# A change to a kernel

A Trainium2 kernel in raw Bass. Each change is traced through the code before it is run; then its result is given, and at the end why.

## The inputs

From the reference program:

~~~python
kernel_name = 'mk_adaln_d1_jaxref_r4_5ee368'
~~~

The reference program's inputs, by name, type and shape:

~~~text
L0_attn_x: float32 [4, 512, 512]
L0_attn_wq: float32 [512, 3072]
L0_attn_wkv_a: float32 [512, 192]
L0_attn_wkv_b: float32 [128, 4096]
L0_attn_wo: float32 [2048, 512]
L0_ffn_wa: float32 [512, 16]
L0_ffn_rg: float32 [16, 512, 256]
L0_ffn_rgb: float32 [16, 256]
L0_ffn_rw1: float32 [16, 512, 256]
L0_ffn_rb1: float32 [16, 256]
L0_ffn_rw2: float32 [16, 256, 512]
L0_ffn_rb2: float32 [16, 512]
L0_ffn_sg: float32 [2, 512, 256]
L0_ffn_sgb: float32 [2, 256]
L0_ffn_sw1: float32 [2, 512, 256]
L0_ffn_sb1: float32 [2, 256]
L0_ffn_sw2: float32 [2, 256, 512]
L0_ffn_sb2: float32 [2, 512]
L0_c: float32 [4, 512]
L0_wmod: float32 [512, 3072]
~~~

## The kernel

This version passes the check below. Parts that the changes do not touch are left out, as marked.

~~~python
from contextlib import ExitStack
import numpy as np
import concourse.bass as bass
from concourse import mybir
ALU = mybir.AluOpType
ACT = mybir.ActivationFunctionType
AX = mybir.AxisListType
F32 = mybir.dt.float32
F32R = mybir.dt.float32r
BF16 = mybir.dt.bfloat16
I32 = mybir.dt.int32
U32 = mybir.dt.uint32
B, S, D = 4, 512, 512
H, NOPE, ROPE, VD, LORA = 16, 128, 64, 128, 128
E, SH, F = 16, 2, 256
P = 128
DC = D // P
FC = F // P
TB = S // P
NT = B * TB
# ... lines 21 to 25 left out
TOP = 2
PB = P
NBLK = (B * S * TOP - E) // PB + E
NE = E + SH
VECS = 6
class Chain:
    def __init__(self, eng, sem, base=0):
        self.eng, self.sem, self.base, self.n = eng, sem, base, 0
    def after(self, ins):
        ins.then_inc(self.sem, 1)
        self.wait()
    def wait(self):
        self.n += 1
        self.eng.wait_ge(self.sem, self.base + self.n)
class Kernel:
# ... lines 41 to 45 left out
        self.mod_d = d("mod_d", [B, VECS * D], F32)
# ... lines 47 to 63 left out
    def ps(self, name, shape, dt, ctx):
        return ctx.enter_context(self.nc.psum_tensor(name, shape, dt))
    def sem(self, name):
        self.sems.append(self.nc.alloc_semaphore(name=name))
        return self.sems[-1]
# ... lines 69 to 73 left out
def split3(nc, out, pairs):
    last = None
    for n, (sh, sl, mh, ml) in enumerate(pairs):
        nc.tensor.matmul(out, sh, mh, start=n == 0, stop=False)
        nc.tensor.matmul(out, sh, ml, start=False, stop=False)
        last = nc.tensor.matmul(out, sl, mh, start=False, stop=n == len(pairs) - 1)
    return last
class Front:
# ... lines 82 to 93 left out
    def stats(self, nc, dve, b, x, seen):
        ch = Chain(dve, self.dch, b * (2 * TB))
# ... lines 96 to 99 left out
        dve.wait_ge(ch.sem, ch.base + ch.n)
        dve.sem_inc(self.step_v, 1)
# ... lines 102 to 104 left out
        dve.wait_ge(ch.sem, ch.base + ch.n)
# ... lines 106 to 114 left out
class Batch:
# ... lines 116 to 128 left out
        self.K = K
# ... lines 130 to 135 left out
    def raw(self, sp, b, e, q, shared):
# ... lines 137 to 141 left out
        for n, src in enumerate((ins["L0_ffn_" + g_][one, row, :], ins["L0_ffn_" + w_][one, row, :],
                                 ins["L0_ffn_" + d_][one, f_, o:o + D // 2])):
            sp.dma_start(self.rw[:, b, n * F:(n + 1) * F], src.rearrange("a p f -> (a p) f")).then_inc(self.raw_in[b], 16)
# ... lines 145 to 166 left out
def stage_front(K, N, X, A, W, modcol):
    nc = K.nc
    NQ = H * ROPE
    NC = LORA + ROPE
# ... lines 171 to 173 left out
    FEW = B - 1
# ... lines 175 to 180 left out
    with ExitStack() as ctx:
# ... lines 182 to 209 left out
        h_hi, h_full, h_lo = K.sem("p_h_hi"), K.sem("p_h_full"), K.sem("p_h_lo")
# ... lines 211 to 228 left out
        def sync(sp):
            def load_x(b):
                sp.dma_start(xs[b % 2][:, :, :], K.ins["L0_attn_x"][batch(b)].rearrange("(t p) n -> p t n", p=P)).then_inc(X.x_in[b % 2], 16)
# ... lines 232 to 249 left out
            def store_h(b):
                sp.wait_ge(h_hi, b * DC + DC)
                sp.wait_ge(h_lo, b * DC + DC)
# ... lines 253 to 266 left out
            def store_mod(v):
                sp.wait_ge(mod_ok, v - 1)
                sp.dma_start(K.mod_d[:, v * D:(v + 1) * D], W.mrow[:, v % 2]).then_inc(mod_out[v % 2], 16)
# ... lines 270 to 282 left out
            sp.dma_start(N.rows[:, :, :], K.ins["c_rope"].rearrange("a p n -> p a n")).then_inc(t_in, 16)
# ... lines 284 to 352 left out
        def scalar(act):
# ... lines 354 to 365 left out
            def take(h):
                act.wait_ge(tr, h + 1)
                nc.scalar.activation(W.wqT[:, :], pw, ACT.Copy).then_inc(ev, 1)
                nc.scalar.activation(W.kvT[:, :], pm[:, 0:KVD], ACT.Copy).then_inc(ev, 1)
# ... lines 370 to 389 left out
            for u in range(2):
                act.sem_inc(out_h[u], 16)
                act.sem_inc(out_q[u], 16)
            act.sem_inc(out_k, KST)
            act.sem_inc(out_c, 16)
# ... lines 395 to 398 left out
            for e in range(2):
                part = wcst[:, :, LORA + e:NC:2]
                for i in range(2):
                    o = P + (e * 2 + i) * HALF
                    nc.scalar.activation(wc[:, :, 0, o:o + HALF], part, ACT.Copy).then_inc(w_hi, 1)
# ... lines 404 to 439 left out
        def vector(dve):
# ... lines 441 to 448 left out
            def h_whole_low(b, c):
                v = b % 2
                dve.wait_ge(h_hi, b * DC + c + 1)
                nc.vector.tensor_scalar(hf[:, c % 2], px[:, c % 2], mc[:, v, 1, c:c + 1], mc[:, v, 0, c:c + 1],
                                        ALU.mult, ALU.add).then_inc(h_full, 1)
                dve.wait_ge(h_full, b * DC + c + 1)
                nc.vector.tensor_tensor(hT[v][:, c, 1], hf[:, c % 2], hT[v][:, c, 0].bitcast(F32), ALU.subtract).then_inc(h_lo, 1)
            def low(h):
# ... lines 457 to 461 left out
            def mod_row(v):
# ... lines 463 to 477 left out
                dve.sem_inc(mod_ok, 1)
# ... lines 479 to 481 left out
            def rope_key(b):
# ... lines 483 to 486 left out
                nc.vector.tensor_tensor(qc[0:ROPE, 1, 0], pc[ROPE:P, 1], tab[ROPE:P, 3], ALU.mult).then_inc(k_rd, 1)
# ... lines 488 to 496 left out
            def rotate(b, g):
                dve.wait_ge(qp, b * NG + g + 1)
                dve.wait_ge(rot, b * NG + g + 1)
                src = pq[:, g % 2 if b == FEW else 0]
# ... lines 501 to 503 left out
            dve.sem_inc(q_rd, 2)
            for credit in (r_lo, k_rd, rot):
                dve.sem_inc(credit, 1)
            dve.wait_ge(silu, 1)
            nc.vector.tensor_tensor(csg, csg, cs, ALU.mult).then_inc(silu, 1)
# ... lines 509 to 516 left out
            for e in range(2):
                part = wcst[:, :, LORA + e:NC:2]
# ... lines 519 to 563 left out
        def tensor(pe):
# ... lines 565 to 636 left out
            for b in range(FEW):
                pe.wait_ge(h_lo, b * DC + DC)
# ... lines 639 to 660 left out
            pe.wait_ge(h_lo, b * DC + DC)
# ... lines 662 to 672 left out
class SecondNorm:
    def __init__(self, K, ctx):
        self.K = K
# ... lines 676 to 680 left out
        self.rows = sb("n_rows", [P, 4, D], F32)
        self.b2 = sb("n_b2", [P, D], F32)
# ... lines 683 to 693 left out
    def prepare(self, pool):
        nc, ins = self.K.nc, self.K.ins["L0_ffn_sb2"]
        self.chain = Chain(pool, self.pch)
        nc.gpsimd.memset(self.acc[:, :, :], 0.0).then_inc(self.acc_used, 1)
        self.chain.after(nc.gpsimd.memset(self.half[:, :], -0.5))
        for e in range(SH):
            pool.dma_start(self.t[:, e], ins[e:e + 1, :].broadcast_to([P, D])).then_inc(self.loaded, 16)
        pool.wait_ge(self.loaded, 16 * SH)
        self.chain.after(nc.gpsimd.tensor_tensor(self.b2[:, :], self.t[:, 0], self.t[:, 1], ALU.add))
    def load(self, pool, b):
        K = self.K
        pool.dma_start(self.x[:, :, :], K.ins["L0_attn_x"][b].rearrange("(t p) n -> p t n", p=P)).then_inc(self.loaded, 16)
        pool.dma_start(self.rows[:, :, :].rearrange("p v n -> p (v n)"),
                       K.mod_d[b:b + 1, 2 * D:6 * D].broadcast_to([P, 4 * D])).then_inc(self.loaded, 16)
    def steps(self, pool, b):
        K, nc, tt = self.K, self.K.nc, self.K.nc.gpsimd.tensor_tensor
        ch = self.chain
        x, t, h = self.x, self.t, self.h
        def tiles(out, a, b_, op, sem):
            for i in range(TB):
                ins = tt(out[:, i:i + 1], a[:, i:i + 1], b_(i), op)
                if sem is ch.sem:
                    ins.then_inc(sem, 1)
                    ch.n += 1
            if sem is ch.sem:
                pool.wait_ge(ch.sem, ch.base + ch.n)
# ... lines 720 to 723 left out
        tiles(t, self.acc, row(0), ALU.mult, ch.sem)
# ... lines 725 to 728 left out
        for i in range(TB):
            nc.gpsimd.tensor_scalar(self.h[:, i], self.x[:, i], self.mv[:, i, 0:1], self.rs[:, i:i + 1],
                                    ALU.subtract, ALU.mult).then_inc(ch.sem, 1)
            ch.n += 1
        pool.wait_ge(ch.sem, ch.base + ch.n)
        tiles(h, h, row(2), ALU.mult, ch.sem)
        tiles(h, h, row(1), ALU.add, ch.sem)
        pool.dma_start(K.h2_d[b * S:(b + 1) * S].rearrange("(t p) n -> p t n", p=P), h[:, :, :]).then_inc(self.h2_out, 16)
        tiles(t, h, lambda i: self.b2[:, :].unsqueeze(1).broadcast_to([P, 1, D]), ALU.add, ch.sem)
        tiles(t, t, row(3), ALU.mult, ch.sem)
        tiles(x, x, tile_of(t), ALU.add, ch.sem)
    def last_share(self, dve, i):
        if i == 0:
            dve.wait_ge(self.loaded, 16 * SH + 32 * B)
        self.K.nc.vector.tensor_tensor(self.acc[:, i], self.acc[:, i], self.rows[:, 0], ALU.mult)
    def last_sums(self, dve, freed):
# ... lines 745 to 747 left out
        dve.sem_inc(freed, 1)
    def last_stats(self, i):
        self.K.nc.vector.bn_stats(self.st[:, i], self.x[:, i]).then_inc(self.dch, 1)
    def last_var(self, dve):
        dve.wait_ge(self.dch, 2 * TB)
        dve.sem_inc(self.step, 1)
# ... lines 754 to 760 left out
    def last_scaled(self, dve, h):
        dve.wait_ge(self.rstd_ok, 1)
        for i in range(TB):
            self.K.nc.vector.tensor_scalar(h[:, i], self.x[:, i], self.mv[:, i, 0:1], self.rs[:, i:i + 1],
                                           ALU.subtract, ALU.mult).then_inc(self.dch, 1)
    def last_modulated(self, dve, h, v, op, n, done=None):
        for i in range(TB):
            dve.wait_ge(self.dch, n * TB + i + 1)
            ins = self.K.nc.vector.tensor_tensor(h[:, i], h[:, i], self.rows[:, v], op).then_inc(self.dch, 1)
# ... lines 770 to 787 stand in the diff
        self.K.nc.vector.bn_stats(self.st[:, i], self.x[:, i]).then_inc(self.dch, 1)
    def stats(self, dve, n):
        nc = self.K.nc
        dve.wait_ge(self.dch, n * (2 * TB) + TB)
        dve.sem_inc(self.step, 1)
# ... lines 793 to 796 left out
def stage_attention(K, N, X, A, front, rotated, mask_z):
# ... lines 798 to 804 left out
    with ExitStack() as ctx:
# ... lines 806 to 881 left out
        with nc.Block() as block:
# ... lines 883 to 952 left out
            def _(pool):
# ... lines 954 to 972 left out
                pool.sem_inc(landed_h, 1)
                pool.wait_ge(b_in[1], 32)
                pool.sem_inc(landed, 1)
                for b in range(1, B):
# ... lines 977 to 983 left out
                    pool.sem_inc(landed_c, 1)
                    if b + 1 < B:
                        pool.wait_ge(h_in[(b + 1) % 2], 16 * (b // 2 + 1))
                        pool.sem_inc(landed_h, 1)
                        pool.wait_ge(b_in[(b + 1) % 2], 32 * (b // 2 + 1))
                        pool.sem_inc(landed, 1)
                    pool.wait_ge(ac, b * (PAIRS * TB) + TB)
                    pool.wait_ge(N.loaded, 16 * SH + 32 * b)
# ... lines 992 to 997 left out
                pool.wait_ge(N.loaded, 16 * SH + 32 * B)
            @block.scalar
            def _(act):
# ... lines 1001 to 1017 left out
                def p_high(g):
                    for k, (src, dst, _) in enumerate(groups):
                        act.wait_ge(pt, g * 3 + k + 1)
                        nc.scalar.activation(pT[:, 0, dst], src, ACT.Copy).then_inc(p_hi, 1)
# ... lines 1022 to 1044 left out
                for b in range(2):
                    act.sem_inc(ws_out[b], 32)
# ... lines 1047 to 1051 left out
            def _(dve):
                dve.sem_inc(p_lo, 1)
                front_vector(dve)
                for landed_ in (landed_h, landed, landed_c):
                    dve.sem_inc(landed_, 1)
                dve.sem_inc(o_lo, 1)
                dve.sem_inc(ac, TB)
                dve.wait_ge(mask_z, 2)
                def softmax(g, between):
                    for i in range(TB):
                        dve.wait_ge(sc, g * 4 + max(i + 1, 2))
                        dve.sem_inc(step_d, 1)
# ... lines 1064 to 1070 left out
                def q_low(g):
                    dve.wait_ge(q_hi, g + 1)
                    nc.vector.scalar_tensor_tensor(out=qT[:, 1], in0=psX[:, :], scalar=SCALE, in1=qT[:, 0].bitcast(F32),
                                                   op0=ALU.mult, op1=ALU.subtract).then_inc(q_lo, 1)
# ... lines 1075 to 1077 left out
                def p_low(g):
                    for k, (src, dst, _) in enumerate(groups):
                        dve.wait_ge(p_hi, g * 3 + k + 1)
                        nc.vector.tensor_tensor(pT[:, 1, dst], src, pT[:, 0, dst].bitcast(F32), ALU.subtract).then_inc(p_lo, 1)
# ... lines 1082 to 1084 left out
                def add_out(n, t, src=psZ[:, :]):
# ... lines 1086 to 1089 left out
                    nc.vector.tensor_tensor(acc[:, t], src, acc[:, t], ALU.add).then_inc(ac, 1)
# ... lines 1091 to 1121 left out
            def _(pe):
# ... lines 1123 to 1189 left out
                pe.sem_inc(ot, 1)
# ... lines 1191 to 1196 left out
def stage_ffn(K, N, w1):
    nc = K.nc
    NU = SH * FC
    LAST = B - 1
    RS = 3
    XS = 4
    NA = 8
    NG = 8
    NS = E + E * E + NBLK + P
    NK = NBLK + 1
    JL = NBLK // XS
    with ExitStack() as ctx:
        sb = lambda n, s, d, c=ctx: K.sb(n, s, d, c)
        w2 = sb("s_w2", [P, SH, FC, 2, D], F32R)
# ... lines 1211 to 1213 left out
        yT = ring2[:, 1:RS].rearrange("p r f s n -> p (r f) s n")
# ... lines 1215 to 1217 left out
        gbr = sb("s_gb", [P, D], F32)
# ... lines 1219 to 1222 left out
            hx = sb("s_hx", [P, 2, TB, D], F32, own)
# ... lines 1224 to 1243 left out
        nb, first, base = sb("s_nb", [P, E], F32), sb("s_first", [P, E], F32), sb("s_base", [P, E], F32)
        bef = sb("s_bef", [P, 2, NBLK], F32)
        bt = N.acc
        h3 = N.h
# ... lines 1248 to 1253 left out
        tt = free[:, 5 * NT * E:5 * NT * E + E * E].rearrange("p (e f) -> p e f", f=E)
# ... lines 1255 to 1258 left out
        rk, low, high = (by_tile(flat_of(n)) for n in range(3))
        rki = by_tile(flat_of(3)).bitcast(I32)
        own = flat_of(4)
        ids = flat_of(5)[:, 0:NT]
        hots = free[:, NT * E:3 * NT * E].rearrange("p (n e) -> p n e", e=E)
        prod = free[:, 3 * NT * E:5 * NT * E].rearrange("p (n e) -> p n e", e=E)
        spots = hx[:, :, :, :].rearrange("p s t n -> p (s t n)").bitcast(F32R).rearrange("p (m n) -> p m n", n=P)
        takes = ring2[:, 0].rearrange("p f s n -> p (f s n)")[:, 0:TOP * NT * NK].rearrange("p (m n) -> p m n", n=NK)
# ... lines 1267 to 1270 left out
        before = small[:, E:E + E * E].rearrange("p (e f) -> p e f", f=E)
        blk, blk1 = (small[:, E + E * E:E + E * E + n] for n in (NBLK, NK))
        line = small[:, NS - P:NS]
        gb4 = N.h
# ... lines 1275 to 1278 left out
        early, end_ = slice(0, LAST * TB), slice(LAST * TB, NT)
        pg = K.ps("s_pg", [P, 2, 2, S], F32, ctx)
        po = K.ps("s_po", [P, 2, D], F32, ctx)
        px = K.ps("s_px", [P, S], F32, ctx)
        pl = K.ps("s_pl", [P, S], F32, ctx)
        pr, pn = pl[:, NT * E:2 * NT * E], pl[:, 0:E]
        py = pl[:, 0:FC * PB]
        pgf = pg[:, :, :, :].rearrange("p a b n -> p (a b) n")
        final = {LAST: [po[:, 0], po[:, 1], px[:, :], pl[:, :]], 2: [pg[:, 0, 0], pg[:, 0, 1], pg[:, 1, 0], pg[:, 1, 1]]}
        sem = lambda n: K.sem("s_" + n)
        many = lambda n, c: [K.sem(f"s_{n}{i}") for i in range(c)]
        hx_in, sw1_in, sw2_in, wa_in = many("hx_in", 2), [K.shared_in, sem("sw1_in1")], many("sw2_in", SH), sem("wa_in")
        gb_in, bt_in, bt_out, c_in, br_in = sem("gb_in"), sem("bt_in"), sem("bt_out"), sem("c_in"), sem("br_in")
        h3_ok, acc_free, base3 = sem("h3_ok"), sem("acc_free"), sem("base3")
        bias_t, bias_ok, wa_hi, wa_ok = sem("bias_t"), sem("bias_ok"), sem("wa_hi"), sem("wa_ok")
        x_t, h_hi, h_lo = sem("x_t"), sem("h_hi"), sem("h_lo")
        lg, lt_ok, lg_t, wa_zero = sem("lg"), sem("lt_ok"), sem("lg_t"), sem("wa_zero")
        gate, up, ge, y_ok, y_hi, y_lo = sem("gate"), sem("up"), sem("ge"), sem("y_ok"), sem("y_hi"), sem("y_lo")
        sh_o, so_ok, base_ok = sem("sh_o"), sem("so_ok"), sem("base_ok")
        dch, sig, mb_ok, ranks, zero = sem("dch"), sem("sig"), sem("mb_ok"), sem("ranks"), sem("zero")
        rk_ok, spots_ok, takes_ok, taken, token_ok = sem("rk_ok"), sem("spots_ok"), sem("takes_ok"), sem("taken"), sem("token_ok")
        tab_ok, h3_out = sem("tab_ok"), sem("h3_out")
        pre1_in, pre2_in, rw1_in, rw2_in = many("pre1_in", RS), many("pre2_in", RS), many("rw1_in", RS), many("rw2_in", RS)
        landed1, landed2 = sem("landed1"), sem("landed2")
        x_in, tr, x_hi, x_lo = many("x_in", XS), sem("tr"), sem("x_hi"), sem("x_lo")
        bs_zero, bs_hi, bs_ok, oh_ok = sem("bs_zero"), sem("bs_hi"), sem("bs_ok"), sem("oh_ok")
        fo, eg, em, et, e_hi, e_lo = sem("fo"), sem("eg"), sem("em"), sem("et"), sem("e_hi"), sem("e_lo")
        step_e, step_p = sem("step_e"), sem("step_p")
        oo, yo_ok, y_out = sem("oo"), sem("yo_ok"), many("y_out", 2)
        r_in, s_in, g4_in = many("r_in", NT), {0: sem("s_in0"), 2: sem("s_in2")}, sem("g4_in")
# ... lines 1309 to 1312 left out
        spot = lambda c, b: po[:, 1] if b in (1, 2) and c % 2 else (px[:, :] if b else pgf[:, c])
        def blocks(eng, step):
            for u in range(XS):
                step(0, u)
            with eng.Fori(1, JL - 1) as j:
                for u in range(XS):
                    step(j, u)
            for j in (JL - 1, JL):
                for u in range(XS):
                    if j * XS + u < NBLK:
                        step(j, u)
        def left(j, u, n):
# ... lines 1325 to 1331 stand in the diff
                def rows(b, s):
                    sp.dma_start(hx[:, s], K.h2_d[b * S:(b + 1) * S].rearrange("(t p) n -> p t n", p=P)).then_inc(hx_in[s], 16)
                def weights(dst1, dst2, e, s1, s2):
                    if dst1 is not None:
                        sp.dma_start(dst1.rearrange("p c s n -> p (c s n)").bitcast(F32),
                                     K.w1s_d[e].rearrange("p c s n -> p (c s n)")).then_inc(s1, 16)
                    if dst2 is not None:
# ... lines 1339 to 1342 left out
                def gbs(b):
                    sp.dma_start(gbr[:, :], K.mod_d[b:b + 1, 5 * D:6 * D].broadcast_to([P, D])).then_inc(gb_in, 16)
# ... lines 1345 to 1349 left out
                sp.dma_start(bst[0:SH], K.ins["L0_ffn_sgb"]).then_inc(wa_in, 16)
                sp.dma_start(bst[SH:2 * SH], K.ins["L0_ffn_sb1"]).then_inc(wa_in, 16)
                rows(2, 0)
                weights(w1[:, 1], None, E + 1, sw1_in[1], None)
                sp.dma_start(small, K.ins["c_small"].broadcast_to([P, NS])).then_inc(c_in, 16)
# ... lines 1355 to 1361 left out
                sp.wait_ge(h_lo, LAST * DC)
# ... lines 1363 to 1365 left out
                sp.dma_start(K.h2_d[LAST * S:B * S].rearrange("(t p) n -> p t n", p=P), h3[:, :, :]).then_inc(h3_out, 16)
# ... lines 1367 to 1370 left out
                sp.wait_ge(up, NU)
# ... lines 1372 to 1378 left out
                sp.wait_ge(up, 2 * NU)
                weights(ring1[:, 1], None, 1, pre1_in[1], None)
                sp.wait_ge(taken, 1)
                weights(None, ring2[:, 0], 0, None, pre2_in[0])
                sp.wait_ge(pre1_in[0], 16)
                sp.sem_inc(landed1, 1)
                sp.wait_ge(pre2_in[0], 16)
                sp.sem_inc(landed2, 1)
                sp.wait_ge(sh_o, 2 * TB)
                for e in (1, 2):
                    weights(None, ring2[:, e], e, None, pre2_in[e])
                for e in (1, 2):
                    sp.wait_ge(pre1_in[e], 16)
# ... lines 1392 to 1400 stand in the diff
                    sp.sem_inc(step_p, 1)
                    sp.dma_start(ring1[:, s].rearrange("p c s n -> p (c s n)").bitcast(F32),
                                 K.w1s_d[bass.ds(e, 1)].rearrange("a p c s n -> (a p) (c s n)")).then_inc(rw1_in[s], 16)
                    sp.dma_start(ring2[:, s].rearrange("p f s n -> p (f s n)").bitcast(F32),
                                 K.w2s_d[bass.ds(e, 1)].rearrange("a p f s n -> (a p) (f s n)")).then_inc(rw2_in[s], 16)
                    sp.wait_ge(rw1_in[s], i * 16)
                    sp.sem_inc(landed1, 1)
                    sp.wait_ge(rw2_in[s], i * 16)
                    sp.sem_inc(landed2, 1)
                with sp.Fori(1, E // RS) as i:
                    for s in range(RS):
# ... lines 1412 to 1417 stand in the diff
                             K.h2T_d.rearrange("p c s n -> p (c s n)")).then_inc(late_in, 16)
                sp.wait_ge(tr, NBLK)
                sp.dma_start(total[0][:, :, :], K.sum_d[0].rearrange("t p n -> p t n")).then_inc(s_in[0], 16)
# ... lines 1421 to 1427 left out
                for i in range(NA):
                    sp.wait_ge(o_out[i], 16 * (NT // NA))
            @block.gpsimd
            def _(pool):
                N.chain = Chain(pool, N.pch)
                nc.gpsimd.memset(ones[:, :], 1.0).then_inc(zero, 1)
                N.last_rstd(pool)
                def spots_of(b):
                    for k in range(TOP):
                        for n in range(b * TB, b * TB + TB):
                            m = nc.gpsimd.tensor_scalar(spots[:, k * NT + n], line, low[:, k, n:n + 1], ids[:, n:n + 1],
                                                        ALU.is_equal, ALU.mult)
                    m.then_inc(spots_ok, 1)
                pool.wait_ge(rk_ok, 1)
# ... lines 1442 to 1449 stand in the diff
                                            ).then_inc(x_in[k % XS], 16)
                def store(k):
                    pool.wait_ge(yo_ok, k + 1)
                    pool.dma_start(K.y_d[k * PB:(k + 1) * PB, :], yo[:, k % 2]).then_inc(y_out[k % 2], 16)
                pool.wait_ge(token_ok, 1)
                pool.wait_ge(tab_ok, 1)
# ... lines 1456 to 1465 stand in the diff
                        load_x(k + XS)
                    if k:
                        store(k - 1)
# ... lines 1469 to 1471 left out
                for i, t in enumerate(turns):
# ... lines 1473 to 1476 left out
                    for k in range(TOP):
# ... lines 1478 to 1481 left out
            def _(act):
# ... lines 1483 to 1485 left out
                def logits(b):
                    act.wait_ge(lg, b + 1)
                    src = px if b == LAST else po[:, 0]
                    nc.scalar.activation(lt[:, :], src[0:2 * E, :], ACT.Copy).then_inc(lt_ok, 1)
                def gelu(b, m):
                    n = place_of[b] * NU + m
                    act.wait_ge(gate, n + 1)
                    if m >= 2 or place_of[b] == B - 1:
                        act.wait_ge(y_lo, n - 1)
                    elif b:
                        act.wait_ge(base_ok, place_of[b] * TB - 1 + m)
                    nc.scalar.activation(ys[:, m % 2], pg[:, m % 2, 0], ACT.Gelu, bias=bT[:, m % FC, m // FC:m // FC + 1]).then_inc(ge, 1)
                def y_high(b, m):
                    act.wait_ge(y_ok, place_of[b] * NU + m + 1)
                    nc.scalar.activation(yT[:, m, 0], ys[:, m % 2], ACT.Copy).then_inc(y_hi, 1)
                def affinity(g, part):
                    act.wait_ge(lg_t, (LAST, B)[g])
# ... lines 1503 to 1534 left out
                def one_hot(k, u):
                    nc.scalar.activation(oh[:, u], sel[:, bass.ds(k, 1)].broadcast_to([P, P]), ACT.Copy).then_inc(oh_ok, 1)
# ... lines 1537 to 1544 left out
                act.wait_ge(tab_ok, 1)
# ... lines 1546 to 1548 left out
                def step(j, u):
# ... lines 1550 to 1559 left out
                    nc.scalar.activation(y2[:, u % 2], pg[:, u % 2, 0, 0:F], ACT.Gelu).then_inc(eg, 1)
# ... lines 1561 to 1563 left out
                    nc.scalar.activation(eT[:, u % 2, 0], py.rearrange("p (f n) -> p f n", f=FC), ACT.Copy).then_inc(e_hi, 1)
                blocks(act, step)
                def scaled(i):
                    t = turns[i]
                    act.wait_ge(r_in[t], 32)
                    if i >= NA:
                        act.wait_ge(o_out[i % NA], 16)
                    nc.scalar.activation(at[:, i % NA], got[i % NG][:, i % (NG // 2) * TOP], ACT.Copy, scale=wt[:, 0, t:t + 1]).then_inc(a_ok, 1)
                act.wait_ge(oo, NBLK)
                for m in range(NU):
                    gelu(LAST, m)
# ... lines 1575 to 1589 stand in the diff
                over = lambda a, part: a[:, part].unsqueeze(2).broadcast_to([P, wide_of(part), E])
                under = lambda a, part: a.unsqueeze(1).broadcast_to([P, wide_of(part), E])
                tt_, v = nc.vector.tensor_tensor, nc.vector
                ch = Chain(dve, dch)
                def h_low(b, c):
                    dve.wait_ge(h_hi, turn(c, b) + 1)
                    tt_(hT[:, b, c, 1], spot(c, b), hT[:, b, c, 0].bitcast(F32), ALU.subtract).then_inc(h_lo, 1)
                def times(b, m):
                    n = place_of[b] * NU + m
                    dve.wait_ge(up, n + 1)
                    dve.wait_ge(ge, n + 1)
                    v.scalar_tensor_tensor(out=ys[:, m % 2], in0=pg[:, m % 2, 1], scalar=bT[:, m % FC, SH + m // FC:SH + m // FC + 1],
                                           in1=ys[:, m % 2], op0=ALU.add, op1=ALU.mult).then_inc(y_ok, 1)
                def y_low(b, m):
                    dve.wait_ge(y_hi, place_of[b] * NU + m + 1)
                    tt_(yT[:, m, 1], ys[:, m % 2], yT[:, m, 0].bitcast(F32), ALU.subtract).then_inc(y_lo, 1)
                def update(b, t):
                    n = b * TB + t
                    if t == 0:
                        dve.wait_ge(bt_in, 16 * b + 16)
                        dve.wait_ge(gb_in, 16 * b + 16)
                    dve.wait_ge(sh_o, n + 1)
                    tt_(ys[:, t % 2], po[:, t % 2], gbr[:, :], ALU.mult).then_inc(so_ok, 1)
                    dve.wait_ge(so_ok, n + 1)
# ... lines 1614 to 1618 left out
                def best(m, hot, g, part):
# ... lines 1620 to 1630 left out
                    else:
                        tt_(mb[:, part], oh1[:, part], oh2[:, part], ALU.add).then_inc(mb_ok, 1)
                def ranked(g, part):
                    dve.wait_ge(ranks, 2 * g + 1)
                    for k, hot in enumerate((oh1, oh2)):
                        ch.after(tt_(t1[:, part], pr[:, part.start * E:part.stop * E].rearrange("p (t e) -> p t e", e=E),
                                     hot[:, part], ALU.mult))
                        ch.after(v.tensor_reduce(rk[:, k, part], t1[:, part], AX.X, ALU.add))
                    ch.after(v.tensor_copy(rki[:, :, part], rk[:, :, part]))
                    ch.after(v.tensor_scalar(rki[:, :, part], rki[:, :, part], PB.bit_length() - 1, None, ALU.logical_shift_right))
                    ch.after(v.tensor_copy(high[:, :, part], rki[:, :, part]))
                    ch.after(v.scalar_tensor_tensor(out=low[:, :, part], in0=high[:, :, part], scalar=-float(PB),
                                                    in1=rk[:, :, part], op0=ALU.mult, op1=ALU.add))
                    dve.sem_inc(rk_ok, 1)
                def counts():
# ... lines 1646 to 1648 left out
                    ch.after(tt_(tt, before, nb[:, :].unsqueeze(1).broadcast_to([P, E, E]), ALU.mult))
                    ch.after(v.tensor_reduce(first[:, :], tt, AX.X, ALU.add))
                def blocks_of():
                    ch.after(tt_(prod, hots, first[:, :].unsqueeze(1).broadcast_to([P, TOP * NT, E]), ALU.mult))
                    ch.after(v.tensor_reduce(own, prod, AX.X, ALU.add))
                    ch.after(tt_(own, own, flat_of(2), ALU.add))
                    for k in range(TOP):
# ... lines 1656 to 1661 stand in the diff
                def shares():
                    ch.after(v.scalar_tensor_tensor(out=pos[:, :, :], in0=by_tile(own), scalar=float(PB), in1=low,
                                                    op0=ALU.mult, op1=ALU.add))
                    ch.after(tt_(mt[:, :], m1[:, :], m2[:, :], ALU.add))
                    ch.after(v.reciprocal(mt[:, :], mt[:, :]))
                    ch.after(tt_(wt[:, 0], m1[:, :], mt[:, :], ALU.mult))
                    ch.after(tt_(wt[:, 1], m2[:, :], mt[:, :], ALU.mult))
                    ch.after(v.tensor_copy(lead[:, :], first[:, :]))
                    ch.after(tt_(first[:, :], first[:, :], nb[:, :], ALU.add))
                    ch.after(tt_(cmp, first[:, :].unsqueeze(1).broadcast_to([P, NBLK, E]),
                                 blk.unsqueeze(2).broadcast_to([P, NBLK, E]), ALU.is_le))
                def tables():
# ... lines 1674 to 1683 left out
                    dve.sem_inc(tab_ok, 1)
# ... lines 1685 to 1694 left out
                v.tensor_copy(bT[:, :, :], po[:, 0, 0:FC * 2 * SH].rearrange("p (f a) -> p f a", f=FC)).then_inc(bias_ok, 1)
# ... lines 1696 to 1708 left out
                h_low(2, 1)
                times(0, 1)
                y_low(0, 1)
                h_low(2, 2)
                h_low(2, 3)
                N.last_modulated(dve, h3, 2, ALU.mult, 3)
                times(0, 2)
                y_low(0, 2)
                N.last_modulated(dve, h3, 1, ALU.add, 4, h3_ok)
                constants_()
                times(0, 3)
# ... lines 1720 to 1734 stand in the diff
                best(m2, oh2, 1, end_)
                times(1, 1)
                y_low(1, 1)
# ... lines 1738 to 1743 stand in the diff
                tables()
                times(1, 3)
                y_low(1, 3)
                tokens()
# ... lines 1748 to 1752 left out
                def rows(k, j, u):
# ... lines 1754 to 1756 left out
                    v.tensor_copy(yo[:, u % 2], po[:, u % 2]).then_inc(yo_ok, 1)
# ... lines 1758 to 1765 left out
                def step(j, u):
                    k = j * XS + u
                    if left(j, u, 1):
                        x_low(k + 1, u + 1)
                    dve.wait_ge(eg, k + 1)
                    tt_(y2[:, u % 2], pg[:, u % 2, 0, F:2 * F], y2[:, u % 2], ALU.mult).then_inc(em, 1)
                    if past(j, u, 1):
                        rows(k - 1, (j * 2 + (u - 1) // 2) * 16, u + 1)
# ... lines 1774 to 1779 stand in the diff
                def combine(its, shared=False):
                    n = done[0]
                    for i in its:
                        t = turns[i]
                        dve.wait_ge(a_ok, i + 1)
                        v.scalar_tensor_tensor(out=at[:, i % NA], in0=got[i % NG][:, i % (NG // 2) * TOP + 1], scalar=wt[:, 1, t:t + 1],
                                               in1=at[:, i % NA], op0=ALU.mult, op1=ALU.add).then_inc(cch, 1)
                    for k, i in enumerate(its):
                        dve.wait_ge(cch, n + k + 1)
                        tt_(at[:, i % NA], at[:, i % NA], gb4[:, turns[i] // TB], ALU.mult).then_inc(cch, 1)
                    for k, i in enumerate(its):
                        b, t = turns[i] // TB, turns[i] % TB
                        dve.wait_ge(cch, n + len(its) + k + 1)
                        if b in s_in:
                            dve.wait_ge(s_in[b], 16)
                        tt_(at[:, i % NA], at[:, i % NA], total[b][:, t], ALU.add).then_inc(cch if shared else o_ok, 1)
                    done[0] = n + (3 if shared else 2) * len(its)
                def finish(its):
                    n = done[0]
                    for i in its:
                        b, t = turns[i] // TB, turns[i] % TB
                        dve.wait_ge(sh_o, place_of[b] * TB + t + 1)
                        dve.wait_ge(cch, n)
                        tt_(total[b][:, t], final[b][t], gb4[:, b], ALU.mult).then_inc(cch, 1)
                    for k, i in enumerate(its):
                        b, t = turns[i] // TB, turns[i] % TB
                        dve.wait_ge(cch, n + k + 1)
                        tt_(at[:, i % NA], at[:, i % NA], total[b][:, t], ALU.add).then_inc(o_ok, 1)
                    done[0] = n + len(its)
                dve.wait_ge(g4_in, 16 * B)
                dve.wait_ge(base3, 1)
                for m in range(NU):
# ... lines 1812 to 1828 stand in the diff
            def _(pe):
                def x_trans(b, c):
                    n = turn(c, b)
                    if n >= 6:
                        pe.wait_ge(h_lo, n if b == LAST and c else n - 1)
                    src = N.h if b in (0, LAST) else hx[:, b % 2]
                    for t in range(TB):
                        m = nc.tensor.transpose(spot(c, b)[:, t * P:(t + 1) * P], src[:, t, c * P:(c + 1) * P], K.ident[:, :])
                    m.then_inc(x_t, 1)
                def router(b):
                    pe.wait_ge(h_lo, turn(DC - 1, b) + 1)
                    if b:
                        pe.wait_ge(lt_ok, b)
# ... lines 1842 to 1846 left out
                def by_token(b):
                    pe.wait_ge(lt_ok, b + 1)
                    for t in range(TB):
                        o = (b * TB + t) * E
                        m = nc.tensor.matmul(pl[:, o:o + E], lt[:, t * P:(t + 1) * P], two[:, :], start=True, stop=True)
                    m.then_inc(lg_t, 1)
                def first_(b, m, a, done):
                    n = place_of[b] * NU + m
                    e, f = m // FC, m % FC
                    h = late if b == 2 else hT[:, b]
                    if a == 0 and n >= 2:
# ... lines 1858 to 1876 stand in the diff
                def part(b, t, ms, dst=None):
                    for m in ms:
                        q = slice(t * P, (t + 1) * P)
                        o, y, w = po[:, t % 2] if dst is None else dst, yT[:, m, :, q], w2[:, m // FC, m % FC]
                        nc.tensor.matmul(o, y[:, 0], w[:, 0], start=m == 0, stop=False)
# ... lines 1882 to 1893 stand in the diff
                def closing(b):
                    n = place_of[b] * NU
                    if b == LAST:
                        pe.wait_ge(yo_ok, NBLK)
                        pe.wait_ge(e_lo, NBLK)
                    for t in range(2):
                        if b == 2:
                            pe.wait_ge(y_ok, n + 3)
                        if t == 0:
                            pe.wait_ge(y_lo, n + NU - 1)
                        part(b, t, range(NU - 1), final[b][t])
                    pe.wait_ge(y_lo, n + NU)
                    for t in range(2):
                        part(b, t, [NU - 1], final[b][t]).then_inc(sh_o, 1)
                    if b == 2:
                        pe.wait_ge(y_ok, n + NU)
                    for t in range(2, TB):
                        part(b, t, range(NU), final[b][t]).then_inc(sh_o, 1)
# ... lines 1912 to 1930 left out
                for m in range(2):
# ... lines 1932 to 1941 left out
                    first_(0, m, 1, up)
# ... lines 1943 to 1946 left out
                first_(0, 2, 0, gate)
                router(0)
                first_(0, 2, 1, up)
                by_token(0)
                router(1)
                first_(0, 3, 0, gate)
# ... lines 1953 to 1989 stand in the diff
                        pe.wait_ge(x_lo, k)
                    for c in range(DC):
                        m = nc.tensor.transpose(px[:, c * P:(c + 1) * P], xg[:, u % XS, c * P:(c + 1) * P], K.ident[:, :])
# ... lines 1993 to 1997 left out
                def gated(k, u, e, s):
# ... lines 1999 to 2011 left out
                    nc.tensor.matmul(pg[:, u % 2, 0], oh[:, u], bs[:, 0], start=False, stop=True).then_inc(fo, 1)
                    return ahead
                def out(k, u, e, s):
# ... lines 2015 to 2021 left out
                    nc.tensor.matmul(po[:, u % 2], oh[:, u], bs[:, 1], start=False, stop=True).then_inc(oo, 1)
                def step(k, e, s, old):
                    j, u = k // XS, k % XS
                    if k + 1 < NBLK:
                        trans(k + 1, (k + 1) // XS, (k + 1) % XS)
# ... lines 2027 to 2029 left out
                    if k == 1:
                        pe.wait_ge(so_ok, 2 * TB)
                    if k:
                        out(k - 1, (k - 1) % XS, *old)
                    pe.wait_ge(em, k + 1)
                    for f in range(FC):
# ... lines 2036 to 2042 stand in the diff
                        now, old = (expert(0), place(0)), None
                    second(1, t)
                    if t == 2:
                        pe.wait_ge(tab_ok, 1)
                        trans(0, 0, 0)
                pe.wait_ge(bs_ok, 1)
                pe.wait_ge(y_ok, 2 * NU)
# ... lines 2050 to 2063 left out
def program(nc, ins, out):
    with ExitStack() as ctx:
        K = Kernel(nc, ctx, ins, out)
        K_N = ExitStack()
        with K_N:
            N = SecondNorm(K, K_N)
# ... lines 2070 to 2072 left out
            K.rows_in, K.shared_in = nc.alloc_semaphore(name="x_rows_in"), nc.alloc_semaphore(name="x_shared_in")
# ... lines 2074 to 2109 left out
~~~

## The check

Each version is built for the chip and then run in the instruction-level simulator with its race detector on. The run must end, and the outputs must be finite and agree with the reference within bounds. A version can fail by a data race, a semaphore race, a deadlock, NaN or inf, wrong values, a read of memory that it has not written, or a refusal by the build. The simulator fills memory that was never written with NaN and refuses most reads of bytes that still belong to an earlier tile.

## Change 1, to the kernel above

~~~diff
--- before.py
+++ after.py
@@ -770,18 +770,11 @@
         if done is not None:
             dve.wait_ge(self.dch, (n + 2) * TB)
             dve.sem_inc(done, 1)
-    def last_base(self, pool, h, done):
-        tt, ch = self.K.nc.gpsimd.tensor_tensor, self.chain
-        for src, op in ((self.b2, ALU.add), (self.rows[:, 3], ALU.mult)):
-            for i in range(TB):
-                tt(h[:, i], h[:, i], src[:, :], op).then_inc(ch.sem, 1)
-                ch.n += 1
-            pool.wait_ge(ch.sem, ch.base + ch.n)
-        for i in range(TB):
-            tt(self.x[:, i], self.x[:, i], h[:, i], ALU.add).then_inc(ch.sem, 1)
-            ch.n += 1
-        pool.wait_ge(ch.sem, ch.base + ch.n)
-        pool.sem_inc(done, 1)
+    def last_base(self, ch, h, gate, i):
+        tt = self.K.nc.vector.tensor_tensor
+        ch.after(tt(h[:, i], h[:, i], self.b2[:, :], ALU.add))
+        ch.after(tt(h[:, i], h[:, i], gate[:, :], ALU.mult))
+        ch.after(tt(self.x[:, i], self.x[:, i], h[:, i], ALU.add))
     def stats_of(self, dve, n, i):
         if i == 0:
             dve.wait_ge(self.x1_ok, n + 1)
@@ -1325,7 +1318,7 @@
             return not isinstance(j, int) or j * XS + u + n < NBLK
         def past(j, u, n):
             return not isinstance(j, int) or j * XS + u >= n
-        tiles_m = {LAST: [[], [], [0], [1, 2]], 2: [[8], [9], [10], [11, 12]]}
+        tiles_m = {LAST: [[], [0], [1, 2], [3, 4]], 2: [[14], [15], [], []]}
         with nc.Block() as block:
             @block.sync
             def _(sp):
@@ -1392,9 +1385,8 @@
                     sp.sem_inc(landed1, 1)
                     sp.wait_ge(pre2_in[e], 16)
                     sp.sem_inc(landed2, 1)
-                sp.wait_ge(base3, 1)
-                for b in range(B):
-                    sp.dma_start(gb4[:, b], K.mod_d[b:b + 1, 5 * D:6 * D].broadcast_to([P, D])).then_inc(g4_in, 16)
+                sp.wait_ge(so_ok, 2 * TB)
+                gbs(LAST)
                 sp.wait_ge(tab_ok, 1)
                 def expert(e, i, s):
                     sp.wait_ge(oo, sp.value_load(lead[0:1, bass.ds(e - 2, 1)], min_val=1, max_val=NBLK))
@@ -1412,6 +1404,9 @@
                         expert(i * RS + s, i, s)
                 for e in range(E // RS * RS, E):
                     expert(e, e // RS, e % RS)
+                sp.wait_ge(base3, 1)
+                for b in range(B):
+                    sp.dma_start(gb4[:, b], K.mod_d[b:b + 1, 5 * D:6 * D].broadcast_to([P, D])).then_inc(g4_in, 16)
                 sp.wait_ge(oo, sp.value_load(lead[0:1, E - 2:E - 1], min_val=1, max_val=NBLK))
                 sp.sem_inc(step_p, 1)
                 sp.dma_start(late.rearrange("p c s n -> p (c s n)").bitcast(F32),
@@ -1442,8 +1437,6 @@
                 pool.wait_ge(x_t, LAST * DC)
                 for b in range(LAST):
                     spots_of(b)
-                pool.wait_ge(rk_ok, 2)
-                spots_of(LAST)
                 def load_x(k):
                     pool.indirect_dma_start(out=xg[:, k % XS], out_offset=None, in_=K.h2_d,
                                             in_offset=bass.IndirectOffsetOnAxis(ap=token[:, k:k + 1], axis=0)
@@ -1456,10 +1449,8 @@
                 pool.wait_ge(h3_out, 16)
                 load_x(0)
                 pool.wait_ge(bs_ok, 1)
-                load_x(1)
-                load_x(2)
-                N.last_base(pool, h3, base3)
-                load_x(XS - 1)
+                for k in range(1, XS):
+                    load_x(k)
                 for k in range(NBLK):
                     if k + XS < NBLK:
                         pool.wait_ge(tr, k + 1)
@@ -1575,15 +1566,13 @@
                     y_high(LAST, m)
                     for i in tiles_m[LAST][m]:
                         scaled(i)
-                for i in range(3, 8):
+                for i in range(5, 14):
                     scaled(i)
                 for m in range(NU):
                     gelu(2, m)
                     y_high(2, m)
                     for i in tiles_m[2][m]:
                         scaled(i)
-                for i in range(13, 16):
-                    scaled(i)
             @block.vector
             def _(dve):
                 wide_of = lambda part: part.stop - part.start
@@ -1656,6 +1645,12 @@
                         half = slice(k * NT, (k + 1) * NT)
                         tt_(takes[:, half], own[:, half].unsqueeze(2).broadcast_to([P, NT, NK]),
                             blk1.unsqueeze(1).broadcast_to([P, NT, NK]), ALU.is_equal).then_inc(takes_ok, 1)
+                def last_spots():
+                    for k in range(TOP):
+                        for n in range(LAST * TB, NT):
+                            m = v.tensor_scalar(spots[:, k * NT + n], line, low[:, k, n:n + 1], ids[:, n:n + 1],
+                                                ALU.is_equal, ALU.mult)
+                    m.then_inc(spots_ok, 1)
                 def tokens():
                     dve.wait_ge(taken, 1)
                     v.tensor_copy(token[:, :], pl[:, 0:NK]).then_inc(token_ok, 1)
@@ -1720,15 +1715,15 @@
                 y_low(0, 3)
                 best(m1, oh1, 0, early)
                 best(m2, oh2, 0, early)
+                h_low(LAST, 0)
                 update(0, 0)
-                h_low(LAST, 0)
-                ranked(0, early)
                 update(0, 1)
                 h_low(LAST, 1)
                 update(0, 2)
                 h_low(LAST, 2)
                 update(0, 3)
                 h_low(LAST, 3)
+                ranked(0, early)
                 times(1, 0)
                 y_low(1, 0)
                 best(m1, oh1, 1, end_)
@@ -1738,6 +1733,7 @@
                 ranked(1, end_)
                 counts()
                 blocks_of()
+                last_spots()
                 times(1, 2)
                 y_low(1, 2)
                 shares()
@@ -1774,6 +1770,13 @@
                     dve.wait_ge(e_hi, k + 1)
                     tt_(eT[:, u % 2, 1], py.rearrange("p (f n) -> p f n", f=FC), eT[:, u % 2, 0].bitcast(F32),
                         ALU.subtract).then_inc(e_lo, 1)
+                    if not past(j, u, XS):
+                        if u == 0:
+                            dve.wait_ge(gb_in, 16 * 3)
+                            dve.wait_ge(h3_out, 16)
+                        N.last_base(ch, h3, gbr, u)
+                        if u == TB - 1:
+                            dve.sem_inc(base3, 1)
                 blocks(dve, step)
                 rows(NBLK - 1, (NBLK - 1) // 2 * 16, NBLK - 1)
                 done = [0]
@@ -1812,17 +1815,20 @@
                     times(LAST, m)
                     y_low(LAST, m)
                     combine(tiles_m[LAST][m])
-                for its in ([3], [4, 5], [6, 7]):
-                    combine(its)
+                for i in (5, 6, 7):
+                    combine([i])
+                combine([8], True)
+                combine([9], True)
+                finish([8, 9])
+                combine([10], True)
+                finish([10])
+                combine([11], True)
+                finish([11])
+                combine([12, 13], True)
                 for m in range(NU):
                     times(2, m)
                     y_low(2, m)
                     combine(tiles_m[2][m], True)
-                    if m:
-                        finish([7 + m])
-                finish([11])
-                combine([13], True)
-                combine([14, 15], True)
                 for i in range(12, 16):
                     finish([i])
             @block.tensor
@@ -1858,19 +1864,16 @@
                         pe.wait_ge(y_ok, n - 1)
                     if b == 0:
                         pe.wait_ge(sw1_in[e], 16)
-                        if m == 0:
-                            pe.wait_ge(h_lo, DC)
                     o = slice(a * F + f * P, a * F + (f + 1) * P)
-                    split3(nc, pg[:, m % 2, a], [(w1[:, e, c, 0, o], w1[:, e, c, 1, o], h[:, c, 0], h[:, c, 1])
-                                                 for c in range(DC)]).then_inc(done, 1)
+                    for c in range(DC):
+                        if b == 0 and m == 0 and a == 0:
+                            pe.wait_ge(h_lo, c + 1)
+                        nc.tensor.matmul(pg[:, m % 2, a], w1[:, e, c, 0, o], h[:, c, 0], start=c == 0, stop=False)
+                        nc.tensor.matmul(pg[:, m % 2, a], w1[:, e, c, 0, o], h[:, c, 1], start=False, stop=False)
+                        r = nc.tensor.matmul(pg[:, m % 2, a], w1[:, e, c, 1, o], h[:, c, 0], start=False, stop=c == DC - 1)
+                    r.then_inc(done, 1)
                 def second(b, t):
-                    i = b * TB + t
-                    if i >= 2:
-                        pe.wait_ge(so_ok, i - 1)
-                    if i == 0:
-                        pe.wait_ge(y_lo, NU)
-                        for e in range(SH):
-                            pe.wait_ge(sw2_in[e], 16)
+                    pe.wait_ge(so_ok, b * TB + t - 1)
                     q = slice(t * P, (t + 1) * P)
                     split3(nc, po[:, t % 2], [(yT[:, m, 0, q], yT[:, m, 1, q], w2[:, m // FC, m % FC, 0], w2[:, m // FC, m % FC, 1])
                                               for m in range(NU)]).then_inc(sh_o, 1)
@@ -1882,12 +1885,16 @@
                         nc.tensor.matmul(o, y[:, 0], w[:, 1], start=False, stop=False)
                         last = nc.tensor.matmul(o, y[:, 1], w[:, 0], start=False, stop=m == NU - 1)
                     return last
-                def first_two(b):
+                def first_two(b, between=None):
                     for t in range(2):
-                        pe.wait_ge(so_ok, b * TB + t - 1)
                         if t == 0:
+                            pe.wait_ge(lt_ok, LAST)
                             pe.wait_ge(y_lo, b * NU + NU - 1)
+                            for e in range(SH):
+                                pe.wait_ge(sw2_in[e], 16)
                         part(b, t, range(NU - 1))
+                        if t == 0 and between is not None:
+                            between()
                     pe.wait_ge(y_lo, b * NU + NU)
                     for t in range(2):
                         part(b, t, [NU - 1]).then_inc(sh_o, 1)
@@ -1953,37 +1960,38 @@
                 by_token(1)
                 router(2)
                 first_(0, 3, 1, up)
-                by_token(2)
-                second(0, 0)
+                first_two(0, lambda: by_token(2))
                 pe.wait_ge(h3_ok, 1)
                 x_trans(LAST, 0)
-                second(0, 1)
                 order(0, early)
+                second(0, 2)
                 x_trans(LAST, 1)
-                second(0, 2)
+                second(0, 3)
                 x_trans(LAST, 2)
-                second(0, 3)
+                first_(1, 0, 0, gate)
                 x_trans(LAST, 3)
-                first_(1, 0, 0, gate)
+                first_(1, 0, 1, up)
                 router(LAST)
-                first_(1, 0, 1, up)
                 pe.wait_ge(rk_ok, 1)
+                first_(1, 1, 0, gate)
                 by_token(LAST)
-                first_(1, 1, 0, gate)
                 first_(1, 1, 1, up)
                 order(1, end_)
                 tally()
                 for m in range(2, NU):
                     first_(1, m, 0, gate)
                     first_(1, m, 1, up)
-                def take():
-                    pe.wait_ge(spots_ok, B)
-                    for k in range(TOP):
+                def take(o):
+                    k = o // NT
+                    if o % NT == 0:
                         pe.wait_ge(takes_ok, k + 1)
-                        for n in range(k * NT, (k + 1) * NT):
-                            r = nc.tensor.matmul(pl[:, 0:NK], spots[:, n], takes[:, n], start=n == 0, stop=n == TOP * NT - 1)
-                    r.then_inc(taken, 1)
-                take()
+                    if o == 0:
+                        pe.wait_ge(spots_ok, LAST)
+                    if o == LAST * TB:
+                        pe.wait_ge(spots_ok, B)
+                    for n in (o, o + 1):
+                        m = nc.tensor.matmul(pl[:, 0:NK], spots[:, n], takes[:, n], start=n == 0, stop=n == TOP * NT - 1)
+                    return m
                 def trans(k, j, u):
                     pe.wait_ge(x_in[u % XS], j * 16 + 16)
                     if past(j, u % XS, 1):
@@ -2036,7 +2044,21 @@
                         m = nc.tensor.transpose(py[:, f * PB:(f + 1) * PB], y2[:, u % 2, f * P:(f + 1) * P], K.ident[:, :])
                     m.then_inc(et, 1)
                     return ahead
-                first_two(1)
+                pe.wait_ge(so_ok, TB)
+                pe.wait_ge(y_lo, NU + NU - 1)
+                o = 0
+                for t in range(2):
+                    for m in range(NU - 1):
+                        q, y, w = slice(t * P, (t + 1) * P), yT[:, m], w2[:, m // FC, m % FC]
+                        for a, i in ((0, 0), (0, 1), (1, 0)):
+                            nc.tensor.matmul(po[:, t], y[:, a, q], w[:, i], start=m + a + i == 0, stop=False)
+                            if o < TOP * NT:
+                                taking = take(o)
+                                o += 2
+                taking.then_inc(taken, 1)
+                pe.wait_ge(y_lo, 2 * NU)
+                for t in range(2):
+                    part(1, t, [NU - 1]).then_inc(sh_o, 1)
                 for t in (2, 3):
                     if t == 3:
                         pe.sem_inc(step_e, 1)
~~~

### Trace

1. Hunks in order.
- `last_base`: moves from Pool to DVE, one tile per call. Touches N.h, N.x, N.b2, gate rows and `ch`/dch.
- `tiles_m`: new spread of tiles.
- SP: `gbs(LAST)` after so_ok 8; the gb4 loads move behind the experts.
- Pool: drops `spots_of(LAST)` and the `last_base` call; load_x 1..3 becomes a loop.
- ACT: new `scaled` ranges.
- DVE: `last_spots` (spots, spots_ok); `h_low(LAST, 0)` earlier, `ranked(0)` later; `last_base` in the first four block steps; new combine/finish order.
- PE: `first_` waits h_lo per c; `first_two(0)` carries by_token(2); x_trans, first_ and router are reordered; `take` is cut into pairs and interleaved with batch 1's part.

2. Constants: B=4, TB=4, NT=16, NU=4, DC=4, LAST=3, TOP=2, NBLK=31+16=47, NK=48, XS=4, JL=11.

3. `last_base` on DVE. `past(j, u, XS)` is false only for j=0, u=0..3, because a register j returns True. Four calls occur, and base3 rises once at u=3, after `ch.after` has waited on the last add. All these calls are outside the Fori, so the Python count in `ch` is sound. At u=0 the waits are gb_in 48 and h3_out 16. Does gb_in reach 48? `update` uses 16 and 32 for batches 0 and 1, and `gbs(LAST)` is the third load. It waits so_ok 8, which the eighth product reading gbr posts, so no reader of gbr is left. mod_d columns 5D:6D equal the former rows[:, 3] (2D+3D). Closed.

4. gb4 is N.h. SP loads it after `sp.wait_ge(base3, 1)`, hence after the last read of h3. h3's DMA store is covered by h3_out, and PE's transposes of h3 by h_low(LAST, 3), which waits for ACT's h_hi after them. DVE's new waits at step 0 need the gbs load and h3's DMA store, both issued before SP's tab_ok wait, so they close no cycle with SP's experts. Closed.

5. PE start. `first_(0,0,0)` waits h_lo 1..4 as c advances, covering both hT halves of each c. `first_two(0)` waits lt_ok 3 (router(2) was issued earlier) and y_lo 3, then y_lo 4; DVE's y_low(0,3) precedes everything it now delays. po[:,0] is released by lt_ok 3. po[:,1], used by spot for batch 2, is released because router(2) waited h_lo 12. sw2_in is waited there too. Closed.

6. Does the reorder of LAST's transposes lock? PE: x_trans(LAST,0), order(0), second(0,2) on so_ok 1, x_trans(LAST,1) on h_lo 13, second(0,3) on so_ok 2, and so on. DVE: h_low(LAST,0), update(0,0), update(0,1), h_low(LAST,1). h3_ok comes before all of these on DVE. After h_low(LAST,3), DVE runs ranked(0), and PE waits rk_ok 1 before by_token(LAST), so the pl bank is not written while ranked reads it. ACT's order in this stretch is left out; no cycle shows in the printed lines.

7. Interleaved take. The loops give 2·3·3=18 slots and 16 pairs (o=0,2,..,30), so `taking` is the pair 30,31 with stop at 31. po and pl are different banks, and `start` at n=0 clears pl only. so_ok 4 and y_lo 7 gate the part; DVE issues last_spots before times(1,2), so the later waits inside do not lock. `taking.then_inc(taken, 1)` sits on the last matmul, and PE matmuls complete in order. Structure is sound.

8. Semaphore counts in take. Pool runs
`for b in range(LAST): spots_of(b)`, each ending `m.then_inc(spots_ok, 1)`: three increments.
DVE now runs last_spots, also ending `m.then_inc(spots_ok, 1)`: one increment.
PE waits `spots_ok, LAST` (3) at o=0 and `spots_ok, B` (4) at o=12.
The value 4 needs all four increments and is unambiguous. The value 3 can be Pool 3, or Pool 2 plus DVE 1. Is DVE's increment ordered after Pool's third, or after PE's wait?

9. Ordering for step 8. Pool begins after rk_ok 1 and x_t 12, then issues 24 tensor_scalars. DVE, after ranked(0), runs times(1,0), best, times(1,1), ranked(1), counts, blocks_of and last_spots. Its printed waits are on up, ge, y_hi, ranks, its own dch and the like, from PE and ACT. PE's order(1), tally and first_ show no printed wait on spots_ok before take. The bodies of order and tally and the head of counts are left out, but the printed work gives no reason for them to wait on Pool's spots. The Trainium skill's architecture page says the engines run in parallel and synchronise only through semaphores, so nothing printed holds DVE behind Pool's third batch. Nor does DVE wait for PE's pass of the 3.

10. Does `takes_ok` close it? `pe.wait_ge(takes_ok, 1)` shows only that DVE finished the first half of takes. DVE's last_spots comes soon after on that same engine, making its increment more likely to be present at PE's wait. The wait covers nothing of Pool's spots. In the bad case PE passes with batch 2 unfinished and reads spots 8..11 at o=8 and o=10 before the wait for 4. Before the change all four increments came from Pool in one order. The suspicion stands: a wait at 3 that different increments can meet.

11. Other aspects of last_spots. spots is hx viewed as 32×128=4096 fp32, all of hx. hx's last transposes precede h_low(2,3) on DVE, so the DVE write follows its readers. Operands line, low and ids are SBUF; low and ids are [P,1] fp32 scalars. One increment on the last of eight instructions is fair on a FIFO engine. Legal and otherwise ordered.

12. Tail. ACT's order is 0..4 with LAST's highs, 5..13, then 14,15; DVE combines in the same order. scaled(13) needs o_out of tile 5, whose combine([5]) depends on nothing later. finish([8,9]) follows combine True and waits cch at the full count. Tiles 14,15 are combined before finish 12..15, and no at slot is reused before its output. Pool's gather waits are left out.

13. Weighing. `last_base` and the reorders close, and no lock or illegal operand shows. The one fault is spots_ok: two unordered engines increment it while PE waits for a partial count of 3. That is an ambiguity of the wait itself, met at the first take, so a semaphore race is forecast; the unready read of spots 8..11 is its consequence and depends on timing. The remaining doubt is an unseen ordering from Pool to DVE.

Verdict before the run: it fails with a semaphore race (chance of passing: 17 in 100).

### Result

The version failed with a data race.

~~~text
RaceCondition: Single-core race (core 0)
READ(s_hx) without proper synchronization with prior op WRITE(s_hx) which is Pool instruction #213, but this READ is only synchronized with Pool instructions through #212.
Prior Instruction I-9401 :  PL TensorScalarPtr out=[dt.float32r@s_hx_set+1024:[[4096, 128], [1, 128]]] in=[dt.float32@n_rows_set+319:[[2048, 128], [1, 128]], dt.float32@n_t_set+1704:[[2048, 128], [1, 1]], dt.float32@n_t_set+1832:[[2048, 128], [1, 1]]] op0=AluOpType.is_equal reverse0=False op1=AluOpType.mult reverse1=False apply_transpose=False is_tensor_scalar_addr=False is_scalar_tensor_tensor=False is_tensor_tensor_scan=False negate_second_output=False 
Current Instruction I-11318 :  PE Matmult out=[dt.float32@s_pl_set:[[512, 128], [1, 48]]] in=[dt.float32r@s_ring2_set+384:[[6144, 128], [1, 48]], dt.float32r@s_hx_set+1024:[[4096, 128], [1, 128]]] start_tensor_calc=False stop_tensor_calc=False tile_size=(128, 128) tile_position=(0, 0) 
~~~

## Trying a fix

Steps 8 to 10 found it: offset 1024 in s_hx is spots[:, 8], written by Pool #213, while PE is ordered only through #212, batch 1's end. DVE's increment must follow Pool's third; a wait in last_spots supplies that without another semaphore.

~~~diff
--- before.py
+++ after.py
@@ -1647,4 +1647,5 @@
                             blk1.unsqueeze(1).broadcast_to([P, NT, NK]), ALU.is_equal).then_inc(takes_ok, 1)
                 def last_spots():
+                    dve.wait_ge(spots_ok, LAST)
                     for k in range(TOP):
                         for n in range(LAST * TB, NT):
~~~

DVE adds its count only after Pool's three, so PE's wait for 3 means batches 0 to 2 and its wait for 4 adds the last. The new wait closes no printed cycle: Pool needs rk_ok 1 and x_t 12, and both precede last_spots. What remains is a second fault that the early stop hid, most likely in the new combine order or in the left-out gather waits. Chance of passing: 80 in 100.

The patched version passed the check.

The run confirms that the patch cures the fault; no chip ran it. The second fault that the try names did not show. It adds more order than needed: DVE holds `last_spots`, and all it issues afterwards, until Pool's third batch, though the two write separate columns, and that overlap is lost. A semaphore of its own, posted by `last_spots` and awaited at `o == LAST * TB` in place of `spots_ok`, would keep it. "Pool needs rk_ok 1 and x_t 12" omits `N.last_rstd(pool)`, whose body is left out.

## Why change 1 failed

The code's counts decide: `y_lo` 7 includes `y_low(1, 2)`, which DVE issues after `last_spots()`. DVE's increment is therefore already in at PE's wait, and 3 proves two Pool batches. Before the change Pool alone posted all four, and PE waited for `B` before its first read. A chip can be harmed: the Trainium skill's architecture page says engines order only through semaphores, so a late Pool leaves stale `hx` bytes.

The trace in hindsight. Steps 8 to 10 found the lines, the 2+1 count and the early read. Step 13 went wrong: "an ambiguity of the wait itself ... so a semaphore race is forecast", with the read as a mere timing-dependent consequence. That ranking was assumed.

Step 10 prepared it by calling DVE's increment only "more likely to be present". Step 7 had the facts unused: y_lo 7 gates the part, and `last_spots` comes before `times(1,2)`. They also exclude step 8's other reading at PE's wait: Pool's three without DVE's one.

With DVE's increment fixed before the wait, what stays unordered is Pool's third batch against PE's read of it, which is a data race. In the patched version DVE's increment still precedes PE's wait, through `y_lo` 7, but it now follows Pool's three.

To carry over. When part of a producer's work moves to another engine but keeps the same semaphore, recount each partial wait with the new engine's increments taken as already in, unless they are ordered after that wait or after the old producer's increments that it is meant to count. If the wait then covers less of the old producer, name the first buffer read left uncovered.
